# A change to a kernel

A Trainium2 kernel in raw Bass. Each change is traced through the code before it is run; then its result is given, and at the end why.

## The inputs

The reference program's inputs, by name, type and shape:

~~~text
x: float32 [4, 1024, 256]
ctx_768: float32 [4, 77, 192]
mask_BxS2_bk0: bool [4, 77]
L0_xattn_ln_x_g: float32 [192]
L0_xattn_ln_x_b: float32 [192]
L0_xattn_ln_l_g: float32 [256]
L0_xattn_ln_l_b: float32 [256]
L0_xattn_qn_g: float32 [64]
L0_xattn_kn_g: float32 [64]
L0_xattn_Wq: float32 [256, 256]
L0_xattn_Wkv: float32 [512, 192]
L0_xattn_Wlkv: float32 [512, 256]
L0_xattn_Wo: float32 [256, 256]
L0_xattn_bo: float32 [256]
L0_ffn_gate_w: float32 [64, 256]
L0_ffn_gate_bias: float32 [64]
L0_ffn_w_gate: float32 [64, 256, 128]
L0_ffn_w_up: float32 [64, 256, 128]
L0_ffn_w_down: float32 [64, 128, 256]
~~~

## The kernel

This version passes the check below. Parts that the changes do not touch are left out, as marked.

~~~python
from contextlib import ExitStack
import numpy as np
import concourse.bass as bass
from concourse import mybir
F32 = mybir.dt.float32
F32R = mybir.dt.float32r
BF16 = mybir.dt.bfloat16
U32 = mybir.dt.uint32
I32 = mybir.dt.int32
U8 = mybir.dt.uint8
ALU = mybir.AluOpType
ACT = mybir.ActivationFunctionType
AX = mybir.AxisListType
P = 128
B, S, D = 4, 1024, 256
NCTX, DCTX = 77, 192
H, DH = 4, 64
TPB = S // P
QT = 4
QW = QT * P
NKT = TPB + 1
NCP = NCTX + 1
NK = S + NCP
STEPS = [(0, 1), (2, 3), (4, 5), (6, 7), (8,)]
VW = DH + 1
# ... lines 26 to 29 left out
NTOK = B * S
DUMP = CAP
ROW = D + 1 + E
LN_EPS = 1e-5
RMS_EPS = 1e-8
BIG = 1e30
# ... lines 36 to 42 stand in the diff
IDLE = 8.0
class Plan:
    def __init__(self, first, second, keys, route0, route1):
        self.tasks = []
        self.units = []
        self.steps = []
        self.blocks = []
        self.first, self.second, self.keys = first, second, keys
# ... lines 51 to 58 stand in the diff
            if second:
                sides = self.spread(self.mix(self.route_tasks(0), key_tasks), pinned, IDLE)
            else:
                sides = self.last_sides(route)
# ... lines 63 to 83 stand in the diff
        cut = [i for i, t in enumerate(route0) if t[0] == "hn_scale"][0]
# ... lines 85 to 92 stand in the diff
        share = (self.cost(tasks) + sum(self.cost(p) for p in pinned) + first_idle) / len(pinned)
        out, i = [], 0
        for n, p in enumerate(pinned):
            room = share - self.cost(p) - (first_idle if n == 0 else 0.0)
            mine = [("idle", first_idle)] if n == 0 and first_idle else []
            while i < len(tasks) and (room > 0 or n == len(pinned) - 1):
                room -= self.cost(tasks[i:i + 1])
                mine.append(tasks[i])
                i += 1
            out.append(mine)
        return out
    def mix(self, a, b):
        out, i, j, done_a, done_b = [], 0, 0, 0.0, 0.0
        all_a, all_b = max(self.cost(a), 0.1), max(self.cost(b), 0.1)
        while i < len(a) or j < len(b):
            if j >= len(b) or (i < len(a) and done_a / all_a <= done_b / all_b):
                done_a += self.cost(a[i:i + 1])
                out.append(a[i])
                i += 1
            else:
                done_b += self.cost(b[j:j + 1])
                out.append(b[j])
                j += 1
        return out
    def add(self, kind, *args):
        if kind in ("ln_turn", "qk", "v", "q_turn", "k_turn", "max", "max_ctx", "qb", "proj", "hn_turn", "logits",
                    "pos"):
            self.units.append((kind, *args))
        if kind == "scores":
            self.steps.append(args)
            if args[2] == 0:
                self.blocks.append(args[:2])
        self.tasks.append((kind, *args))
    def key_tasks(self):
# ... lines 127 to 133 stand in the diff
                    if j + 1 == NKT:
                        continue
                out.append(t)
                for _ in range(2):
                    if behind:
                        out.append(behind.pop(0))
            if j % 2 == 1 or j == NKT - 1:
                pair = j // 2
                behind += [("rs", pair), ("norm", pair), ("hi", pair), ("lo", pair)]
                for k in range(2 * pair, j + 1):
                    if k < TPB:
                        behind.append(("q_turn", k))
                    behind.append(("k_turn", k))
# ... lines 147 to 186 stand in the diff
            return ctx.enter_context(nc.semaphore(name))
        slot_rows = nc.dram_tensor("slot_rows", [E * CAP, ROW], F32).ap()
        odd_sum = nc.dram_tensor("odd_sum", [NTOK + DUMP, D], F32).ap()
        first_sem = sem("loaded")
        s = {"loaded": first_sem}
        names = ["const_made", "rows_free", "vec_step", "pool_step", "x_loaded", "xres_loaded", "xres_based", "ctx_loaded",
                 "mask_loaded", "mask_made", "stats_done", "z_made", "unit_full", "emptied_act", "emptied_vec",
                 "summed", "normed", "hi_made", "lo_made", "head_copied0", "head_copied1", "head_copied2", "head_copied3", "neg_made", "scores_full", "probs_made",
# ... lines 195 to 206 left out
        with ExitStack() as p2:
            phase2(nc, a, out, slot_rows, odd_sum, s, added, fresh, p2)
def rsqrt(v, link, x, shifted, y, t):
    link(v.tensor_scalar(shifted, x.bitcast(U32), 1, None, ALU.logical_shift_right))
    link(v.tensor_scalar(y.bitcast(I32), shifted, -1.0, float(MAGIC), ALU.mult, ALU.add))
    for _ in range(3):
# ... lines 213 to 218 stand in the diff
    wqkv = sb("wqkv_s", [P, 2, 3 * D])
    wkvx = sb("wkvx_s", [DCTX // 2, 2, 2 * D])
    wo = sb("wo_s", [VW, H, D + 1])
    gate = sb("gate_s", [P, 2, E])
    gate_bias = sb("gate_bias_s", [P, E])
    bo = sb("bo_s", [P, D])
    ln_g, ln_b = sb("ln_g_s", [P, 2]), sb("ln_b_s", [P, 2])
    lx_g, lx_b = sb("lx_g_s", [DCTX // 2, 2]), sb("lx_b_s", [DCTX // 2, 2])
    qk_g = sb("qk_g_s", [P, 2 * DH])
    gam = sb("gam", [P, H, DH])
    ident = sb("ident", [P, P])
# ... lines 230 to 234 left out
    token_id = sb("token_id", [P, TPB])
    K = sb("K", [P, H, NK], F32R)
    Kb = sb("Kb", [VW, H, NK], F32R)
    Kn = sb("Kn", [P, H, NK], F32R)
    V = sb("V", [P, H, NKT, VW])
    Vn = sb("Vn", [P, H, NKT, VW])
    Q = [sb("Q0", [P, H, QW], F32R), sb("Q1", [P, H, QW], F32R)]
    Q1n = sb("Q1n", [P, H, QW], F32R)
    QL = [sb("QL0", [P, H, QT, VW]), sb("QL1", [P, H, QT, VW])]
# ... lines 244 to 247 left out
    xin = sb("xin", [P, TPB, D])
    xctx = sb("xctx", [NCTX, DCTX])
# ... lines 250 to 253 left out
    mask_row = sb("mask_row", [1, 2, QT, NCP], F32R)
    bn = sb("bn", [P, NKT, 6])
    mv = sb("mv", [P, NKT, 2])
    st_v, st_y, st_t, st_r = (sb(n, [P, NKT]) for n in ("st_v", "st_y", "st_t", "st_r"))
    st_i = sb("st_i", [P, NKT], U32)
    ln_s, ln_nb = sb("ln_s", [P, NKT]), sb("ln_nb", [P, NKT])
# ... lines 260 to 262 left out
    sq = sb("sq", [P, 2, 2 * H, DH])
# ... lines 264 to 268 left out
    mx = sb("mx", [P, QT])
# ... lines 270 to 273 left out
    rows = [sb("rows0", [P, QT, ROW]), sb("rows1", [P, QT, ROW])]
# ... lines 275 to 286 left out
    slot_idx = [sb("slot_idx0", [P, QT, 8], U32), sb("slot_idx1", [P, QT, 8], U32)]
    ps_s = ctx.enter_context(nc.psum_tensor("ps_s", [P, 2, 2, QW], F32))
    ps_o = ctx.enter_context(nc.psum_tensor("ps_o", [P, QW], F32))
    ps_u = ctx.enter_context(nc.psum_tensor("ps_u", [P, SIDE, 512], F32))
# ... lines 291 to 295 left out
    with nc.Fori(0, B - 1) as b:
        attend(nc, a, out, slot_rows, odd_sum, s, scattered, filled, main, Plan(True, True, True, True, True), b)
        fresh()
    attend(nc, a, out, slot_rows, odd_sum, s, scattered, filled, main, Plan(True, False, False, True, True), B - 1)
    fresh()
def setup(nc, a, out, slot_rows, s, m):
    with ExitStack() as ctx:
        empty = m["rows"][0][:, 0:2, :]
        ctx.enter_context(nc.allow_non_contiguous_dma(reason="small constants"))
        with nc.Block() as block:
# ... lines 306 to 311 stand in the diff
                    sp.dma_start(dst[:], src).then_inc(s["loaded"], 16)
                sp.dma_start(m["gate_bias"][:], a["gate_bias"].to_broadcast([P, E])).then_inc(s["loaded"], 16)
                sp.dma_start(m["bo"][:], a["bo"].to_broadcast([P, D])).then_inc(s["loaded"], 16)
                sp.dma_start(m["qk_g"][:], a["qk_g"].to_broadcast([P, 2 * DH])).then_inc(s["loaded"], 16)
                sp.wait_ge(s["const_made"], 2)
                sp.dma_start(m["wo"][0:DH, :, 0:D], a["wo"]).then_inc(s["loaded"], 16)
                sp.wait_ge(s["loaded"], 16 * LOADS)
            @block.gpsimd
            def _(pool):
                n = 0
                def link(ins):
                    nonlocal n
                    n += 1
                    ins.then_inc(s["pool_step"], 1)
                    pool.wait_ge(s["pool_step"], n)
                link(pool.memset(m["wo"][:], 0.0))
                pool.memset(m["wo"][DH:VW, :, D:D + 1], 1.0).then_inc(s["const_made"], 2)
# ... lines 329 to 332 left out
                link(pool.memset(m["ident"][:], 0.0))
                link(pool.affine_select(out=m["ident"][:], in_=m["ident"][:], compare_op=ALU.not_equal, fill=1.0,
                                        base=0, pattern=[[-1, P]], channel_multiplier=1))
                link(pool.memset(m["ones"][:], 1.0))
                link(pool.affine_select(out=m["tri"][:], in_=m["ones"][:], compare_op=ALU.is_gt, fill=0.0,
                                        base=0, pattern=[[1, P]], channel_multiplier=-1))
                link(pool.iota(m["slot_base"][:], pattern=[[CAP, E]], base=1, channel_multiplier=0,
                               allow_small_or_imprecise_dtypes=True))
                link(pool.iota(m["group_no"][:], pattern=[[1, G]], base=0, channel_multiplier=0,
# ... lines 342 to 363 stand in the diff
                                           m["qk_g"][:, DH:2 * DH], ALU.mult, ALU.mult)
def attend(nc, a, out, slot_rows, odd_sum, s, scattered, filled, m, plan, b):
    K, Kb, Kn, V, Vn, Q, Q1n, QL, QL1n = (m[n] for n in ("K", "Kb", "Kn", "V", "Vn", "Q", "Q1n", "QL", "QL1n"))
    ps_s, ps_o, ps_u, probs, oT, qbT = (m[n] for n in ("ps_s", "ps_o", "ps_u", "probs", "oT", "qbT"))
    ident, lnT, z, st, raw, sq = (m[n] for n in ("ident", "lnT", "z", "st", "raw", "sq"))
    xin, xres, rows, hnT = (m[n] for n in ("xin", "xres", "rows", "hnT"))
    QUAD_SCATTERS = 16 * QT * TOPK
    def unit_owner(u):
        return "vec" if u[0] in ("max", "max_ctx", "proj", "pos") else "act"
    units, steps, blocks = plan.units, plan.steps, plan.blocks
# ... lines 374 to 380 stand in the diff
        return ps_u[:, unit_no[u] % SIDE, :]
    def wait_full(eng, u):
        eng.wait_ge(s["unit_full"], unit_no[u] + 1)
    def count_empty(u):
        return sum(unit_owner(w) == unit_owner(u) for w in units[:unit_no[u] + 1])
    def wait_empty(eng, u):
        eng.wait_ge(s["emptied_" + unit_owner(u)], count_empty(u))
    def rows_of(j):
        return P if j < TPB else NCTX
    def q_place(j):
        return (Q[0], QL[0], j) if j < QT else (Q1n, QL1n, j - QT)
    x_dram = a["x"].rearrange("(b t p) d -> b p t d", b=B, p=P)
    out_dram = out[0:NTOK, :].rearrange("(b t p) d -> b p t d", b=B, p=P)
    def of_batch(ap, n):
        return ap[n] if isinstance(n, int) else ap[bass.ds(n, 1)][0]
# ... lines 396 to 402 stand in the diff
            for use, i, n in ((plan.first, 0, b), (plan.second, 1, b + 1)):
                if use:
                    n_mask += 2
                    sp.dma_start(m["mask_u8"][:, i:i + 1], of_batch(a["mask_col"], n)).then_inc(s["mask_loaded"], 16)
                    sp.dma_start(m["mask_row8"][:, i, :], of_batch(a["mask_row"], n)).then_inc(s["mask_loaded"], 16)
            def load_residual(x):
                sp.dma_start(xres[:], of_batch(x_dram, b)[:, QT * x:QT * x + QT, :]).then_inc(s["xres_loaded"], 16)
            if plan.route0:
                load_residual(0)
            if plan.keys and not plan.first:
                zero = rows[1][:, 0:2, 0:D]
                sp.dma_start(slot_rows.rearrange("(e p t) r -> p e (t r)", p=P, t=2),
                             rows[0][:, 0:2, :].rearrange("p t r -> p (t r)").unsqueeze(1).to_broadcast(
                                 [P, E, 2 * ROW])).then_inc(filled, 16)
                sp.dma_start(out[NTOK:NTOK + DUMP, :].rearrange("(p t) d -> p t d", t=2), zero).then_inc(filled, 16)
                sp.dma_start(odd_sum.rearrange("(p t) d -> p t d", p=P),
                             rows[1][:, 0:1, 0:D].to_broadcast([P, (NTOK + DUMP) // P, D])).then_inc(filled, 16)
            def copy_head(h):
                for dst, src in ((K[:, h, :], Kn[:, h, :]), (Kb[0:DH, h, :], Kn[0:DH, h, :]),
                                 (V[:, h, :, :], Vn[:, h, :, :]), (Q[1][:, h, :], Q1n[:, h, :]),
                                 (QL[1][:, h, :, :], QL1n[:, h, :, :])):
                    sp.dma_start(dst.bitcast(F32), src.bitcast(F32)).then_inc(s[f"head_copied{h}"], 16)
            def keys_made():
                wait_empty(sp, ("k_turn", NKT - 1))
                sp.wait_ge(s["lo_made"], (NKT + 1) // 2)
            stored = 0
            for t in plan.tasks:
# ... lines 430 to 434 left out
                if t[0] == "o_copy" and t[1] == 1 and plan.second:
                    if t[2] == 0:
                        keys_made()
                    sp.wait_ge(s["values_done"], len(STEPS) * (block_no[t[1:]] + 1))
                    copy_head(t[2])
                if t[0] == "store":
                    stored += 1
                    x = t[1]
                    wait_empty(sp, ("proj", x, QT - 1, H - 1))
                    sp.dma_start(of_batch(out_dram, b)[:, QT * x:QT * x + QT, :], xres[:]).then_inc(s["x2_stored"], 16)
                if t == ("logits", 0, QT - 1):
                    sp.wait_ge(s["x2_stored"], 16)
                    sp.wait_ge(s["hn_made"], QT)
                    load_residual(1)
            if stored:
                sp.wait_ge(s["x2_stored"], 16 * stored)
            if plan.keys and not plan.first:
                sp.wait_ge(filled, 16 * 3)
        @block.gpsimd
        def _(pool):
            n = 0
            def add_bias(x):
                pool.wait_ge(s["xres_loaded"], 16 * (x + 1))
                for j in range(QT):
                    pool.tensor_tensor(xres[:, j, :], xres[:, j, :], m["bo"][:], ALU.add).then_inc(s["xres_based"], 1)
# ... lines 460 to 483 left out
        def _(pe):
# ... lines 485 to 487 left out
            for t in plan.tasks:
# ... lines 489 to 499 left out
                elif kind in ("qk", "v"):
                    j = t[1]
                    rj = rows_of(j)
                    wait_empty(pe, ("ln_turn", j))
                    w = P if j < TPB else DCTX // 2
                    if kind == "qk":
                        dst = bank(t)[0:rj, 0:2 * D] if j < TPB else bank(t)[0:rj, D:2 * D]
                    else:
                        dst = bank(t)[0:rj, 0:D]
                    for c in range(2):
                        if j < TPB:
                            rhs = m["wqkv"][:, c, 0:2 * D] if kind == "qk" else m["wqkv"][:, c, 2 * D:3 * D]
                        else:
                            rhs = m["wkvx"][:, c, 0:D] if kind == "qk" else m["wkvx"][:, c, D:2 * D]
                        i = pe.matmul(dst, lnT[0:w, j % 2, c, 0:rj], rhs, start=(c == 0), stop=(c == 1))
                    i.then_inc(s["unit_full"], 1)
                elif kind in ("q_turn", "k_turn"):
                    j = t[1]
                    rj = rows_of(j)
                    pair = j // 2
                    pe.wait_ge(s["hi_made"], pair + 1)
                    pe.wait_ge(s["lo_made"], pair + 1)
                    h0 = 0 if kind == "q_turn" else H
                    for h in range(H):
                        i = pe.transpose(bank(t)[:, h * P:h * P + rj], st[0:rj, j % 2, h0 + h, :], ident[0:rj, 0:rj])
# ... lines 525 to 555 stand in the diff
                        pe.wait_ge(s["probs_made"], n - 1)
                    for i_kt, kt in enumerate(STEPS[st_]):
                        rk = rows_of(kt)
                        dst = ps_s[0:rk, n % 2, i_kt, :]
                        pe.matmul(dst, K[:, h, kt * P:kt * P + rk], Q[x][:, h, :], start=True, stop=False)
                        i = pe.matmul(dst, Kb[:, h, kt * P:kt * P + rk], qbT[max_no[(x, h)] % 2][:],
                                      start=False, stop=True)
                    i.then_inc(s["scores_full"], 1)
                elif kind == "values":
# ... lines 565 to 569 left out
                    for i_kt, kt in enumerate(STEPS[st_]):
                        rk = rows_of(kt)
                        i = pe.matmul(ps_o[0:VW, :], V[0:rk, h, kt, :], probs[0:rk, n % 2, i_kt, :],
                                      start=(kt == 0), stop=(kt == NKT - 1))
                    i.then_inc(s["values_done"], 1)
                elif kind == "proj":
# ... lines 576 to 588 left out
                elif kind == "logits":
                    n = logit_units.index(t)
                    wait_empty(pe, ("hn_turn",) + t[1:])
                    for c in range(2):
                        i = pe.matmul(bank(t)[:, 0:E], hnT[:, n % 2, c, :], m["gate"][:, c, :],
                                      start=(c == 0), stop=(c == 1))
                    i.then_inc(s["unit_full"], 1)
                elif kind == "pos":
                    n = [u for u in units if u[0] == "pos"].index(t)
                    pe.wait_ge(s["sel_made"], n + 1)
                    for tile in range(QT):
                        dst = bank(t)[:, tile * E:(tile + 1) * E]
# ... lines 601 to 605 left out
        @block.scalar
        def _(act):
            for t in plan.tasks:
                kind = t[0]
                if kind in ("ln_turn", "qk", "v", "q_turn", "k_turn", "qb", "hn_turn", "logits"):
                    wait_full(act, t)
# ... lines 612 to 618 stand in the diff
                    act.activation(z[0:rj, j % 2, 0:w], src, ACT.Identity, scale=m["ln_s"][0:rj, j:j + 1],
                                   bias=m["ln_nb"][0:rj, j:j + 1]).then_inc(s["z_made"], 1)
                elif kind == "ln_turn":
                    j = t[1]
                    rj = rows_of(j)
                    w = P if j < TPB else DCTX // 2
                    g_, b_ = (m["ln_g"], m["ln_b"]) if j < TPB else (m["lx_g"], m["lx_b"])
                    if j >= 2:
                        wait_full(act, ("v", j - 2))
                    for c in range(2):
                        i = act.activation(lnT[0:w, j % 2, c, 0:rj], bank(t)[0:w, c * P:c * P + rj], ACT.Identity,
                                           scale=g_[:, c:c + 1], bias=b_[:, c:c + 1])
                    i.then_inc(s["emptied_act"], 1)
                elif kind == "qk":
                    j = t[1]
                    rj = rows_of(j)
                    h0 = 0 if j < TPB else H
# ... lines 636 to 639 left out
                    src = bank(t)[0:rj, h0 * DH:2 * D]
                    act.activation(raw[0:rj, j % 4, h0:2 * H, :], src, ACT.Copy)
                    act.activation(sq[0:rj, j % 2, h0:2 * H, :], src, ACT.Square).then_inc(s["emptied_act"], 1)
# ... lines 643 to 657 left out
                elif kind == "q_turn":
                    j = t[1]
                    dst, _, at = q_place(j)
# ... lines 661 to 669 left out
                elif kind == "qb":
                    x, h = t[1:]
                    n = max_no[(x, h)]
                    if n >= 2:
                        act.wait_ge(s["scores_full"], step_no[blocks[n - 2] + (len(STEPS) - 1,)] + 1)
                    act.activation(qbT[n % 2][:], bank(t)[0:VW, :], ACT.Copy).then_inc(s["emptied_act"], 1)
                elif kind == "scores":
# ... lines 677 to 684 left out
                    else:
                        act.wait_ge(s["mask_made"], 4 if plan.first and plan.second else 2)
                        act.activation(probs[0:NCTX, n % 2, 0, :], ps_s[0:NCTX, n % 2, 0, :], ACT.Exp,
                                       bias=m["mask_bias"][:, 1 - x:2 - x]).then_inc(s["probs_made"], 1)
                elif kind == "o_copy":
                    x, h = t[1:]
                    n = block_no[(x, h)]
                    act.wait_ge(s["values_done"], len(STEPS) * (n + 1))
                    act.activation(oT[x][:, h, :], ps_o[0:VW, :], ACT.Copy).then_inc(s["o_copied"], 1)
# ... lines 694 to 716 left out
        def _(v):
            n_vec = 0
            def link(ins):
                nonlocal n_vec
                n_vec += 1
                ins.then_inc(s["vec_step"], 1)
                v.wait_ge(s["vec_step"], n_vec)
            made = 0
            for use, i in ((plan.first, 0), (plan.second, 1)):
                if use:
                    v.wait_ge(s["mask_loaded"], 64 if plan.first and plan.second else 32)
                    v.tensor_scalar(m["mask_bias"][:, i:i + 1], m["mask_u8"][:, i:i + 1], BIG, -BIG, ALU.mult,
                                    ALU.add).then_inc(s["mask_made"], 1)
                    v.tensor_scalar(m["mask_row"][:, i, :, 0:NCTX],
                                    m["mask_row8"][:, i, :].unsqueeze(1).to_broadcast([1, QT, NCTX]), BIG, -BIG,
                                    ALU.mult, ALU.add).then_inc(s["mask_made"], 1)
            n_quad = 0
            for t in plan.tasks:
                kind = t[0]
# ... lines 736 to 761 stand in the diff
                    at = 2 * H * (j % 2)
                    v.tensor_reduce(m["rs_v"][:, j // 2 % 2, at:at + 2 * H], sq[:, j % 2, :, :], AX.X, ALU.add
                                    ).then_inc(s["summed"], 1)
                elif kind in ("rs", "norm", "lo"):
                    pair = t[1]
                    n = min(2, NKT - 2 * pair)
# ... lines 768 to 770 left out
                    if kind == "rs":
                        v.wait_ge(s["summed"], min(2 * pair + 2, NKT))
                        link(v.tensor_scalar(r, r, 1.0 / DH, RMS_EPS ** 2, ALU.mult, ALU.max))
                        rsqrt(v, link, r, shifted, y, half)
                    elif kind == "norm":
                        flat = raw[:, a0:a0 + n, :, :].rearrange("p a h d -> p (a h) d")
                        link(v.tensor_tensor(flat, flat, y.unsqueeze(2).to_broadcast([P, nr, DH]), ALU.mult))
                        mine = raw[:, a0:a0 + n, 0:H, :]
                        v.tensor_tensor(mine, mine, m["gam"][:].unsqueeze(1).to_broadcast([P, n, H, DH]), ALU.mult
                                        ).then_inc(s["normed"], 1)
                    else:
                        v.wait_ge(s["hi_made"], pair + 1)
                        if 2 * pair < TPB:
                            _, ql, at = q_place(2 * pair)
                            for i in range(2):
                                v.tensor_tensor(ql[:, :, at + i, 0:DH], raw[:, a0 + i, 0:H, :], st[:, i, 0:H, 0:DH],
                                                ALU.subtract)
                        v.tensor_tensor(st[:, 0:n, H:2 * H, DH:2 * DH], raw[:, a0:a0 + n, H:2 * H, :],
                                        st[:, 0:n, H:2 * H, 0:DH], ALU.subtract).then_inc(s["lo_made"], 1)
                elif kind == "max":
                    x, h, tile, half = t[1:]
                    v.tensor_reduce(m["mp"][:, tile, half:half + 1], bank(t)[:, :], AX.X, ALU.max
                                    ).then_inc(s["emptied_vec"], 1)
                elif kind == "max_ctx":
                    v.tensor_reduce(m["mp"][:, :, 2:3], bank(t)[:, 0:QT * NCP].rearrange("p (q k) -> p q k", q=QT),
                                    AX.X, ALU.max).then_inc(s["emptied_vec"], 1)
                elif kind == "neg":
# ... lines 798 to 804 stand in the diff
                    v.wait_ge(s["xres_based"], QT * x + tile + 1)
                    link(v.reciprocal(m["rden"][:], bank(t)[:, D:D + 1]))
                    i = v.scalar_tensor_tensor(xres[:, tile, :], bank(t)[:, 0:D], m["rden"][:], xres[:, tile, :],
                                               ALU.mult, ALU.add)
                    i.then_inc(s["emptied_vec"], 1)
                    wait_empty(v, t)
                    if h == H - 1:
                        link(v.bn_stats(m["bnC"][:, tile, :], xres[:, tile, :]))
                        link(v.bn_aggr(m["mvC"][:, tile, :], m["bnC"][:, tile, :]))
                elif kind == "hn_scale":
                    if n_quad:
                        v.wait_ge(s["hn_made"], QT * n_quad)
                    link(v.tensor_scalar(m["c_v"][:], m["mvC"][:, :, 1], LN_EPS, None, ALU.add))
                    rsqrt(v, link, m["c_v"][:], m["c_i"][:], m["c_y"][:], m["c_t"][:])
                    v.scalar_tensor_tensor(m["c_nb"][:], m["mvC"][:, :, 0], -1.0, m["c_y"][:], ALU.mult, ALU.mult
                                           ).then_inc(s["hn_scaled"], 1)
                elif kind == "gates":
# ... lines 822 to 826 left out
                    wait_empty(v, ("logits", x, QT - 1))
# ... lines 828 to 900 left out
                    v.scalar_tensor_tensor(m["slot_idx"][x][:], m["k8"][:], -1.0, m["adj"][:], ALU.add, ALU.add
                                           ).then_inc(s["slots_made"], 1)
def phase2(nc, a, out, slot_rows, odd_sum, s, added, fresh, ctx):
    def sb(name, shape, dt=F32):
        return ctx.enter_context(nc.sbuf_tensor(name, shape, dt))
# ... lines 906 to 913 left out
    ident = sb("ident2", [P, P])
# ... lines 915 to 925 left out
    def at(c, it, n=0, k=1):
        return k * (c + n) + (it * (k * RING) if not isinstance(it, int) else 0)
    with nc.Block() as block:
        @block.sync
        def _(sp):
# ... lines 931 to 937 left out
            def reload(c, it):
                sp.wait_ge(s["y_full"], at(c, it, 1 - RING + START))
                sp.wait_ge(s["y_made"], at(c, it, 1 - RING + START))
# ... lines 941 to 945 left out
        def _(pe):
            def turn(c, it):
                pe.wait_ge(s[f"x_in{c % RING}"], 16 * (c // RING + 1) + (it * 16 if not isinstance(it, int) else 0))
                pe.wait_ge(s["turned_copied"], at(c, it, START - 1))
# ... lines 950 to 954 left out
            def gate_up(c, it):
                pe.wait_ge(s[f"w_loaded{c % RING}"], 16 * (c // RING + 1) + (it * 16 if not isinstance(it, int) else 0))
                pe.wait_ge(s["turned_copied"], at(c, it, START + 1))
                pe.wait_ge(s["h_made"], at(c, it, START - 1))
# ... lines 959 to 964 left out
            def down(c, it):
                pe.wait_ge(s["h_made"], at(c, it, START + 1))
                pe.wait_ge(s["y_made"], at(c, it, START - 1))
# ... lines 968 to 985 left out
        def _(act):
            def copy(c, it):
                act.wait_ge(s["rows_turned"], at(c, it, 1))
                act.wait_ge(s["gate_up"], at(c, it, START - 1))
                act.activation(xT[:, c % 2, :, :], ps_x[:, c % 2, :, :], ACT.Copy).then_inc(s["turned_copied"], 1)
            def gate(c, it):
                act.wait_ge(s["gate_up"], at(c, it, START + 1))
                act.wait_ge(s["h_made"], at(c, it, START - 1))
# ... lines 994 to 1004 left out
        def _(v):
            def hidden(c, it):
                v.wait_ge(s["silu_made"], at(c, it, 1))
                v.wait_ge(s["y_full"], at(c, it, START - 1))
                v.tensor_tensor(hid[:, c % 2, :], silu[:, c % 2, :], ps_g[:, c % 2, 1, :], ALU.mult
                                ).then_inc(s["h_made"], 1)
            def weigh(c, it):
                r = c % RING
                v.wait_ge(s["y_full"], at(c, it, START + 1))
                v.wait_ge(s["add_done"], at(c, it, START - RING + 1))
# ... lines 1015 to 1019 left out
                v.tensor_copy(ids[:, r, :].unsqueeze(2), xr[:, r, :, D:D + 1]).then_inc(s["y_made"], 1)
# ... lines 1021 to 1029 left out
        def _(pool):
            def add(c, it):
                r = c % RING
                for t in range(2):
                    pool.indirect_dma_start(
                        out=(out, odd_sum)[c % 2], out_offset=bass.IndirectOffsetOnAxis(ap=ids[:, r, t:t + 1], axis=0),
                        in_=y[:, r, t, :], in_offset=None, bounds_check=NTOK + DUMP - 1, oob_is_err=True,
                        compute_op=ALU.add).then_inc(added[c % 2], 16)
            def step(c, it):
                pool.wait_ge(s["y_made"], at(c, it, START + 1))
# ... lines 1040 to 1042 left out
            pool.memset(ident[:], 0.0).then_inc(s["pool_step"], 1)
# ... lines 1044 to 1047 left out
            for c in range(2):
                pool.wait_ge(s["y_made"], at(c, 0, START + 1))
# ... lines 1050 to 1055 left out
def join(nc, out, odd_sum, s, ctx):
# ... lines 1057 to 1061 left out
    with nc.Block() as block:
        @block.sync
        def _(sp):
            for n in range(PARTS):
                if n >= BUFS:
                    sp.wait_ge(s[f"w_loaded{n % BUFS}"], 16 * (n // BUFS))
                sp.dma_start(even[:, n % BUFS, :, :], out_v[n]).then_inc(s[f"x_in{n % BUFS}"], 16)
                sp.dma_start(odd[:, n % BUFS, :, :], odd_v[n]).then_inc(s[f"x_in{n % BUFS}"], 16)
        @block.vector
        def _(v):
# ... lines 1072 to 1076 left out
        def _(act):
# ... lines 1078 to 1121 left out
~~~

## The check

Each version is built for the chip and then run in the instruction-level simulator with its race detector on. The run must end, and the outputs must be finite and agree with the reference within bounds. A version can fail by a data race, a semaphore race, a deadlock, NaN or inf, wrong values, a read of memory that it has not written, or a refusal by the build. The simulator fills memory that was never written with NaN and refuses most reads of bytes that still belong to an earlier tile.

## Change 1, to the kernel above

~~~diff
--- before.py
+++ after.py
@@ -36,7 +36,7 @@
 MAGIC = 0x5F3759DF
 SIDE = 3
 RING = 8
-COST = {"idle": 8.0, "z": 0.3, "ln_turn": 0.8, "qk": 1.4, "v": 0.9, "rs": 2.6, "norm": 1.8, "hi": 2.0, "lo": 2.2,
+COST = {"idle": 8.0, "lag": 1.5, "z": 0.3, "ln_turn": 0.8, "qk": 1.4, "v": 0.9, "rs": 2.6, "norm": 1.8, "hi": 2.0, "lo": 2.2,
         "q_turn": 0.7, "k_turn": 0.7, "kv_done": 0.0, "max": 0.7, "max_ctx": 0.9, "neg": 0.5, "qb": 0.6,
         "proj": 1.0, "store": 0.0, "hn_scale": 2.6, "hn": 0.4, "hn_turn": 0.6, "logits": 0.6, "gates": 3.8,
         "groups": 3.2, "best": 3.5, "pos": 0.8, "slots": 2.0, "weights": 2.5, "scatter": 0.0}
@@ -51,8 +51,8 @@
         self.route0, self.route1 = route0, route1
         key_tasks = self.key_tasks() if keys else []
         route = self.route_tasks(1) if route1 else []
+        todo = []
         if first:
-            self.maxes(1, 0)
             if keys:
                 self.add("stats")
             pinned = [self.max_tasks(1, h) for h in range(1, H)] + [self.max_tasks(0, 0) if second else []]
@@ -63,21 +63,20 @@
                 route = sides.pop()
             for h in range(H):
                 if h == H - 1 and second:
-                    self.block(1, h, sides[h] + pinned[h])
+                    todo.append((1, h, sides[h] + pinned[h]))
                 else:
-                    self.block(1, h, self.mix(sides[h], pinned[h]))
+                    todo.append((1, h, self.mix(sides[h], pinned[h])))
         else:
-            for t in [("stats",)] + key_tasks:
+            for t in key_tasks + self.max_tasks(0, 0):
                 self.add(*t)
-            self.maxes(0, 0)
         if second:
-            pinned = [self.max_tasks(0, h) for h in range(1, H)] + [[]]
+            pinned = [self.max_tasks(0, h) for h in range(1, H)] + [self.max_tasks(2, 0)]
             sides = self.spread(route, pinned, 0.0)
-            for h in range(H):
-                self.block(0, h, self.mix(sides[h], pinned[h]))
-        else:
-            for t in route:
-                self.add(*t)
+            todo += [(0, h, self.mix(sides[h], pinned[h])) for h in range(H)]
+            route = []
+        self.attention(todo)
+        for t in route:
+            self.add(*t)
     def last_sides(self, route1):
         route0 = self.route_tasks(0)
         proj = [[t for t in route1 if t[0] == "proj" and t[3] == h] for h in range(H)]
@@ -85,8 +84,8 @@
         cut2 = route0.index(("logits", 0, QT - 1)) + 1
         rest = route0[cut2:]
         n = len(rest) // 2
-        return [route0[:cut], route0[cut:cut2], self.mix(proj[0] + proj[1], rest[:n]), self.mix(proj[2], rest[n:]),
-                proj[3] + [t for t in route1 if t[0] != "proj"]]
+        return [route0[:cut], route0[cut:cut2], self.mix(proj[0], rest[:n]) + proj[1],
+                self.mix(rest[n:], []) + proj[2], proj[3] + [t for t in route1 if t[0] != "proj"]]
     def cost(self, tasks):
         return sum(COST[t[0]] for t in tasks)
     def spread(self, tasks, pinned, first_idle):
@@ -127,7 +126,7 @@
         out = [("z", 0), ("z", 1), ("ln_turn", 0)]
         behind = []
         for j in range(NKT):
-            for t in (("qk", j), ("v", j), ("ln_turn", j + 1)):
+            for t in (("ln_turn", j + 1), ("qk", j), ("v", j)):
                 if t[0] == "ln_turn":
                     if j + 2 < NKT:
                         out.append(("z", j + 2))
@@ -147,40 +146,38 @@
         return out + behind + [("kv_done",)]
     def max_tasks(self, x, h):
         out = [("max", x, h, t, half) for t in range(QT) for half in range(2)]
-        return out + [("max_ctx", x, h), ("neg", x, h), ("qb", x, h)]
-    def maxes(self, x, h):
-        for t in self.max_tasks(x, h):
-            self.add(*t)
+        return out + [("max_ctx", x, h), ("neg", x, h), ("lag",), ("qb", x, h)]
     def route_tasks(self, x):
         out = [("proj", x, t, h) for t in range(QT) for h in range(H)]
         out += [("store", x), ("hn_scale", x), ("hn", x, 0)]
         for t in range(QT):
-            out.append(("hn_turn", x, t))
             if t + 1 < QT:
                 out.append(("hn", x, t + 1))
-            out.append(("logits", x, t))
+            out.append(("hn_turn", x, t))
+            if t:
+                out.append(("logits", x, t - 1))
+        out.append(("logits", x, QT - 1))
         return out + [("gates", x), ("groups", x), ("best", x), ("pos", x), ("slots", x), ("weights", x),
                       ("scatter", x)]
-    def block(self, x, h, side):
-        side = list(side)
-        n = len(STEPS)
-        self.add("scores", x, h, 0)
-        slots = 2 * n - 1
-        at = 0
-        whole, done = self.cost(side), 0.0
-        for s in range(n):
+    def attention(self, todo):
+        order = [(x, h, s) for x, h, _ in todo for s in range(len(STEPS))]
+        self.add("scores", *order[0])
+        for n, (x, h, s) in enumerate(order):
+            if s == 0:
+                side = list(todo[n // len(STEPS)][2])
+                whole, done, at = self.cost(side), 0.0, 0
+                slots = 2 * len(STEPS) - 2
             for kind in ("scores", "values"):
-                if kind == "scores":
-                    if s + 1 >= n:
-                        continue
-                    self.add("scores", x, h, s + 1)
-                else:
+                if kind == "values":
                     self.add("values", x, h, s)
+                elif n + 1 < len(order):
+                    self.add("scores", *order[n + 1])
                 at += 1
-                while side and (at == slots or done < whole * at / slots):
+                while side and (at >= slots or done < whole * at / slots):
                     done += self.cost(side[:1])
                     self.add(*side.pop(0))
-        self.add("o_copy", x, h)
+            if s == len(STEPS) - 1:
+                self.add("o_copy", x, h)
 def build(nc, a, out):
     with ExitStack() as ctx:
         def sem(name):
@@ -213,6 +210,27 @@
         link(v.scalar_tensor_tensor(t, y, -0.5, y, ALU.mult, ALU.mult))
         link(v.tensor_tensor(t, t, x, ALU.mult))
         link(v.scalar_tensor_tensor(y, t, 1.5, y, ALU.add, ALU.mult))
+def layernorm_stats(v, link, s, m):
+    v.wait_ge(s["x_loaded"], 16)
+    v.wait_ge(s["ctx_loaded"], 16)
+    for j in range(NKT):
+        src = m["xin"][:, j, :] if j < TPB else m["xctx"][:]
+        i = v.bn_stats(m["bn"][0:(P, NCTX)[j == TPB], j, :], src)
+    link(i)
+    for j in range(NKT):
+        i = v.bn_aggr(m["mv"][0:(P, NCTX)[j == TPB], j, :], m["bn"][0:(P, NCTX)[j == TPB], j, :])
+    link(i)
+    mean, var = m["mv"][:, :, 0], m["mv"][:, :, 1]
+    link(v.tensor_scalar(m["st_v"][:], var, LN_EPS, None, ALU.add))
+    rsqrt(v, link, m["st_v"][:], m["st_i"][:], m["ln_s"][:], m["st_t"][:])
+    lat = slice(0, TPB)
+    link(v.tensor_tensor(m["st_v"][:, lat], m["ln_s"][:, lat], m["ln_s"][:, lat], ALU.mult))
+    link(v.tensor_tensor(m["st_v"][:, lat], m["st_v"][:, lat], var[:, lat], ALU.mult))
+    link(v.tensor_scalar(m["st_v"][:, lat], m["st_v"][:, lat], LN_EPS, None, ALU.add))
+    rsqrt(v, link, m["st_v"][:, lat], m["st_i"][:, lat], m["st_r"][:, lat], m["st_t"][:, lat])
+    link(v.tensor_tensor(m["ln_s"][:, lat], m["ln_s"][:, lat], m["st_r"][:, lat], ALU.mult))
+    v.scalar_tensor_tensor(m["ln_nb"][:], mean, -1.0, m["ln_s"][:], ALU.mult, ALU.mult
+                           ).then_inc(s["stats_done"], 1)
 def phase1(nc, a, out, slot_rows, odd_sum, s, scattered, filled, fresh, ctx):
     def sb(name, shape, dt=F32):
         return ctx.enter_context(nc.sbuf_tensor(name, shape, dt))
@@ -306,6 +324,9 @@
             LOADS = 11
             @block.sync
             def _(sp):
+                sp.dma_start(m["xin"][:], a["x"].rearrange("(b t p) d -> b p t d", b=B, p=P)[0]
+                             ).then_inc(s["x_loaded"], 16)
+                sp.dma_start(m["xctx"][:], a["ctx"][0]).then_inc(s["ctx_loaded"], 16)
                 for dst, src in ((m["wqkv"], a["wqkv"]), (m["wkvx"], a["wkvx"]), (m["gate"], a["gate"]),
                                  (m["ln_g"], a["ln_g"]), (m["ln_b"], a["ln_b"]), (m["lx_g"], a["lx_g"]),
                                  (m["lx_b"], a["lx_b"])):
@@ -342,22 +363,29 @@
                                allow_small_or_imprecise_dtypes=True))
                 link(pool.iota(m["token_id"][:], pattern=[[P, TPB]], base=0, channel_multiplier=1,
                                allow_small_or_imprecise_dtypes=True))
+                link(pool.memset(m["rows"][1][:], 0.0))
+                link(pool.memset(m["slot_idx"][1][:], 1 << 20))
+                link(pool.memset(m["Kb"][DH:VW, :, :].bitcast(F32), 1.0))
+                link(pool.memset(m["Kn"][:, :, NK - 1:NK].bitcast(F32), 0.0))
             @block.vector
             def _(v):
                 v.memset(m["one_row"][:].bitcast(F32), 1.0)
-                v.memset(m["Kb"][DH:VW, :, :].bitcast(F32), 1.0)
                 v.memset(m["V"][:], 1.0)
                 v.memset(m["Vn"][:], 1.0)
-                v.memset(m["mv"][:], 1.0)
                 v.memset(m["raw"][:], 1.0)
-                v.memset(m["sq"][:], 1.0)
                 v.memset(m["carry"][:], 0.0)
                 v.memset(m["QL1n"][:], 0.0)
-                v.memset(m["rows"][1][:], 0.0)
-                v.memset(m["slot_idx"][1][:], 1 << 20)
-                v.memset(m["Kn"][:].bitcast(F32), 0.0)
                 v.memset(m["K"][:, :, NK - 1:NK].bitcast(F32), 0.0)
                 v.memset(m["mask_row"][:].bitcast(F32), -BIG)
+                v.memset(m["sq"][:], 1.0)
+                n_vec = 0
+                def link(ins):
+                    nonlocal n_vec
+                    n_vec += 1
+                    ins.then_inc(s["vec_step"], 1)
+                    v.wait_ge(s["vec_step"], n_vec)
+                link(v.memset(m["mv"][:], 1.0))
+                layernorm_stats(v, link, s, m)
                 v.wait_ge(s["loaded"], 16 * LOADS)
                 for h in range(H):
                     v.scalar_tensor_tensor(m["gam"][:, h, :], m["qk_g"][:, 0:DH], DH ** -0.5,
@@ -374,7 +402,8 @@
     unit_no = {u: i for i, u in enumerate(units)}
     step_no = {u: i for i, u in enumerate(steps)}
     block_no = {u: i for i, u in enumerate(blocks)}
-    max_no = {u: i for i, u in enumerate([t[1:] for t in plan.tasks if t[0] == "qb"])}
+    neg_no = {u: i for i, u in enumerate([t[1:] for t in plan.tasks if t[0] == "qb"])}
+    max_no = {u: i for i, u in enumerate(([(1, 0)] if plan.first else []) + list(neg_no))}
     proj_units = [u for u in units if u[0] == "proj"]
     logit_units = [u for u in units if u[0] == "logits"]
     def bank(u):
@@ -396,7 +425,7 @@
     with nc.Block() as block:
         @block.sync
         def _(sp):
-            if plan.keys:
+            if plan.keys and plan.first:
                 sp.dma_start(xin[:], of_batch(x_dram, b + 1)).then_inc(s["x_loaded"], 16)
                 sp.dma_start(m["xctx"][:], of_batch(a["ctx"], b + 1)).then_inc(s["ctx_loaded"], 16)
             n_mask = 0
@@ -525,31 +554,35 @@
                     i.then_inc(s["unit_full"], 1)
                 elif kind in ("max", "max_ctx", "qb"):
                     x, h = t[1:3]
-                    keys = K if x == 1 else Kn
+                    keys, quad = (Kn, 0) if x == 0 else (K, 1)
+                    ctx = 0 if x == 1 else 1
+                    if x == 2:
+                        pe.wait_ge(s["head_copied0"], 16 * 5)
                     if x == 0:
                         wait_empty(pe, ("k_turn", NKT - 1))
                     if kind == "max":
                         tile, half = t[3:5]
-                        i = pe.matmul(bank(t)[:, :], Q[x][:, h, tile * P:(tile + 1) * P],
+                        i = pe.matmul(bank(t)[:, :], Q[quad][:, h, tile * P:(tile + 1) * P],
                                       keys[:, h, half * 512:(half + 1) * 512], start=True, stop=True)
                     elif kind == "max_ctx":
                         pe.wait_ge(s["mask_made"], 4 if plan.first and plan.second else 2)
                         pe.matmul(bank(t)[:, 0:QT * NCP], m["one_row"][:],
-                                  m["mask_row"][:, 1 - x, :, :].rearrange("o q k -> o (q k)"), start=True, stop=False,
+                                  m["mask_row"][:, ctx, :, :].rearrange("o q k -> o (q k)"), start=True, stop=False,
                                   skip_group_check=True)
                         for tile in range(QT):
                             i = pe.matmul(bank(t)[:, tile * NCP:(tile + 1) * NCP],
-                                          Q[x][:, h, tile * P:(tile + 1) * P], keys[:, h, S:NK],
+                                          Q[quad][:, h, tile * P:(tile + 1) * P], keys[:, h, S:NK],
                                           start=False, stop=(tile == QT - 1), skip_group_check=True)
                     else:
-                        pe.wait_ge(s["neg_made"], max_no[(x, h)] + 1)
+                        pe.wait_ge(s["neg_made"], neg_no[(x, h)] + 1)
                         for tile in range(QT):
-                            i = pe.transpose(bank(t)[0:VW, tile * P:(tile + 1) * P], QL[x][:, h, tile, :], ident[:])
+                            i = pe.transpose(bank(t)[0:VW, tile * P:(tile + 1) * P], QL[quad][:, h, tile, :], ident[:])
                     i.then_inc(s["unit_full"], 1)
                 elif kind == "scores":
                     x, h, st_ = t[1:]
                     n = step_no[t[1:]]
-                    wait_empty(pe, ("qb", x, h))
+                    if (x, h) in neg_no:
+                        wait_empty(pe, ("qb", x, h))
                     if x == 0:
                         pe.wait_ge(s[f"head_copied{h}"], 16 * 5)
                     if n >= 2:
@@ -612,7 +645,8 @@
                 if kind == "z":
                     j = t[1]
                     rj, w = rows_of(j), (D if j < TPB else DCTX)
-                    act.wait_ge(s["stats_done"], 1)
+                    if plan.first:
+                        act.wait_ge(s["stats_done"], 1)
                     if j >= 2:
                         wait_full(act, ("ln_turn", j - 2))
                     src = xin[:, j, :] if j < TPB else m["xctx"][:]
@@ -736,26 +770,7 @@
                 if kind in ("max", "max_ctx", "proj", "pos"):
                     wait_full(v, t)
                 if kind == "stats":
-                    v.wait_ge(s["x_loaded"], 16)
-                    v.wait_ge(s["ctx_loaded"], 16)
-                    for j in range(NKT):
-                        src = xin[:, j, :] if j < TPB else m["xctx"][:]
-                        i = v.bn_stats(m["bn"][0:rows_of(j), j, :], src)
-                    link(i)
-                    for j in range(NKT):
-                        i = v.bn_aggr(m["mv"][0:rows_of(j), j, :], m["bn"][0:rows_of(j), j, :])
-                    link(i)
-                    mean, var = m["mv"][:, :, 0], m["mv"][:, :, 1]
-                    link(v.tensor_scalar(m["st_v"][:], var, LN_EPS, None, ALU.add))
-                    rsqrt(v, link, m["st_v"][:], m["st_i"][:], m["ln_s"][:], m["st_t"][:])
-                    lat = slice(0, TPB)
-                    link(v.tensor_tensor(m["st_v"][:, lat], m["ln_s"][:, lat], m["ln_s"][:, lat], ALU.mult))
-                    link(v.tensor_tensor(m["st_v"][:, lat], m["st_v"][:, lat], var[:, lat], ALU.mult))
-                    link(v.tensor_scalar(m["st_v"][:, lat], m["st_v"][:, lat], LN_EPS, None, ALU.add))
-                    rsqrt(v, link, m["st_v"][:, lat], m["st_i"][:, lat], m["st_r"][:, lat], m["st_t"][:, lat])
-                    link(v.tensor_tensor(m["ln_s"][:, lat], m["ln_s"][:, lat], m["st_r"][:, lat], ALU.mult))
-                    v.scalar_tensor_tensor(m["ln_nb"][:], mean, -1.0, m["ln_s"][:], ALU.mult, ALU.mult
-                                           ).then_inc(s["stats_done"], 1)
+                    layernorm_stats(v, link, s, m)
                 elif kind == "v":
                     j = t[1]
                     wait_empty(v, ("qk", j))
@@ -798,7 +813,7 @@
                     x, h = t[1:]
                     wait_empty(v, ("max_ctx", x, h))
                     link(v.tensor_reduce(m["mx"][:], m["mp"][:], AX.X, ALU.max))
-                    v.tensor_scalar(QL[x][:, h, :, DH:VW], m["mx"][:].unsqueeze(2), -1.0, None, ALU.mult
+                    v.tensor_scalar(QL[1 if x else 0][:, h, :, DH:VW], m["mx"][:].unsqueeze(2), -1.0, None, ALU.mult
                                     ).then_inc(s["neg_made"], 1)
                 elif kind == "proj":
                     x, tile, h = t[1:]
~~~

### Trace

1. Hunks in order.
 - `COST` gains `"lag"`.
 - `Plan` collects blocks in `todo`, adds `max_tasks(2, 0)` to the last block, and drops `maxes(1, 0)` and the first plan's `stats`.
 - `last_sides`, `key_tasks` and `route_tasks` are reordered.
 - `block` becomes `attention`, one pipeline over all blocks (`ps_s`, `ps_o`, `probs`).
 - `layernorm_stats` is a helper, called from `setup` too.
 - `setup` loads `xin` and `xctx`, moves memsets to Pool, and clears only the last column of `Kn`.
 - `max_no` is split into `neg_no` and `max_no`.
 - PE takes x == 2 (K, `Q[1]`, `QL[1]`, waiting `head_copied0`). `scores` waits for `qb` conditionally, and `z` waits for stats only under `plan.first`.

2. `lag`. Do engines choke on it? The printed chains compare kinds, and `add` puts it in neither `units` nor `steps`; only `cost` looks it up, and the entry exists. "idle" is already such a kind. Closed.

3. `attention` indices. `slots` = 2*5-2 = 8.
 - Each step makes two increments of `at`. After `values` of s = 3, `at` is 8, and `at >= slots` drains the whole side.
 - `scores(next, 0)` is added at s = 4, after the side.
 - So `qb` of the next block, pinned in this side, precedes it in every queue. For (1,3) the side is `sides[3] + pinned[3]`, so `qb(0,0)` precedes `scores(0,0,0)`.
 - On the last block `n + 1 < len(order)` is false and no score is added.

4. Does the overlap between blocks break `ps_s` or `ps_o`?
 - Score n = 5 is issued before values 4, and its wait is `probs_made >= n - 1` = 4: exps 0 to 3 done. Slot 1 was last used by step 3. Correct.
 - ScalarE runs exp 5, then `o_copy`, which waits `values_done` 5; PE issues values 4 without waiting for `o_copy`. PE score 6 waits `probs_made` 5, which exp 4 gives. No cycle.
 - `values(next, 0)` comes after `o_copy` in task order. Its wait on `o_copied` is in lines 565 to 569, left out and unchanged.

5. Does `scores(0,0,0)` waiting `head_copied0 >= 80` hang before `values(1,3,4)`? Sync copies head 0 at `o_copy(1,0)`, after `keys_made()` and `values_done >= 5`. `keys_made` needs the last `k_turn` and the `lo`s, which sit in the sides of blocks (1,0) to (1,3), drained by step 3 of (1,3). Those wait on neither head copies nor later tasks. Closed.

6. `qbT` slots in the main plan. `neg_no` order is (1,1),(1,2),(1,3),(0,0)..(0,3),(2,0).
 - `max_no` puts (1,0) at 0, so (2,0) is 8, slot 0. The next attend reads (1,0), slot 0.
 - ScalarE waits for `blocks[6]` = (0,2), last step, the previous user of slot 0.
 - In the plan without `first`, (2,0) is 4, slot 0, waiting for `blocks[2]` = (0,2).
 - `neg_no` of (2,0) is 7 there or 4 here, matching the `neg_made` count.
 - `scores(1,0)` skips the wait since (1,0) is not in `neg_no`. Its data comes from the earlier Block, like `gam`, which also crosses a Block without a semaphore.

7. Who writes what (2,0) reads? `K`, `Q[1]` and `QL[1]` head 0 arrive by `copy_head(0)`, five DMAs of 16 = 80, and PE waits `16 * 5`. The Trainium skill (DMA page) states that only the full count means landed. Five DMAs share the semaphore, but 80 is the full total, so no partial sum can pass.
 - Does `neg(2,0)` race the DMA writing `QL[1]` column DH? `neg` waits on `max_ctx` emptied, behind `unit_full`, behind PE's wait. Ordered.
 - The next overwrite of head 0 comes after values of (1,0) in the next attend.
 - Mask: `ctx` is 1 for x = 2, the row of batch b + 1, whose keys K then holds. For x = 1 it is 0, as before.

8. Key order: z0, z1, ln_turn0, z2, ln_turn1, qk0, v0, z3, ln_turn2.
 - z(j+2) waits for ln_turn(j) full, earlier. ln_turn(j+1) waits for v(j-1) full, earlier; ln_turn2 waits v0.
 - `lnT` slot 1 is written by ln_turn1 while qk0 reads slot 0.
 - Last trip, j = 8: `continue` skips ln_turn 9.
 - `behind` holds eight tasks per pair against up to twelve pops per two trips, so lo0 lands in trip 2, before qk4 reuses `raw[0]`.
 - Ring units are emptied at their own task, so a unit three back is always earlier.

9. Route order: hn1, hn_turn0, hn2, hn_turn1, logits0, hn3, hn_turn2, logits1. `hnT` has two slots; hn_turn2 needs logits0 read, and it is earlier. The ScalarE wait is left out. `last_sides`: proj of h = 0, 1, 2 sit in blocks 2, 2, 3, all after `o_copy(1,h)`, and h = 3 after the attention.

10. Setup stats. `xin` has its own `x_loaded`, `xctx` its own `ctx_loaded`, one DMA of 16 each, both waited. `mv` is linked before `bn_aggr`. The z of the first plan reads `ln_s` and `ln_nb` in a later Block, with no `stats_done` needed. Does a leftover `vec_step` spoil the first plan's links? The `fresh()` between them would be in lines 291 to 295, left out; the printed ones follow each attend. `pool_step` already starts from zero in setup, so clearing there is the evident use; not decided by printed lines.

11. `Kn` clear. Columns 0 to 1023 come from k_turn 0 to 7, 1024 to 1100 from j = 8 with 77 rows; column 1101 is `NK - 1`, cleared by Pool. The transpose gives 128 partitions, since `st` holds both halves. Pool memsets touch SBUF only, and `Kb` starts at partition 64. `rows[1]` and `slot_idx[1]` keep their values, linked, before the fill.

12. Last increments. `emptied_act` of `qb(2,0)` and setup's `stats_done` may be waited by nobody before a clear. The final `o_copied` of (0,3) shows no printed waiter either, and the Block end must already order plain writes such as `gam`. No new fault is shown.

13. Forecast. Every new wait points to an earlier task and each slot count agrees. The riskiest access is `neg(2,0)` writing `QL[1]` over the copied head; `pe.wait_ge(s["head_copied0"], 16 * 5)` closes it. The remaining doubt is the left-out clearing after setup. A pass is expected.

Verdict before the run: it passes the check (chance of passing: 85 in 100).

### Result

The version passed the check.

## Why change 1 passed

A near version deadlocked:

~~~text
DeadlockException: Deadlock detected!
simulate(): machine quiescent with 37 timeline(s) still parked — deadlock:
  core 0 I-1043: parked on SemWait { wait: SyncWait { sync_type: semaphore, id: 114, ant_name: Some("emptied_act"), wait_mode: sem_ge_imm, wait_value: Some(3), wait_reg: None }, receive_overhead_ns: 7 }
  core 0 I-1342: parked on SemWait { wait: SyncWait { sync_type: semaphore, id: 96, ant_name: Some("barrier_Pool_Activation_PE_DVE_SP_gather"), wait_mode: sem_ge_imm, wait_value: Some(4), wait_reg: None }, receive_overhead_ns: 8 }
[cut]
~~~

From that version to this one (the hunks that bear on the fault; 2 others are left out):

~~~diff
--- before.py
+++ after.py
@@ -211,4 +211,25 @@
         link(v.tensor_tensor(t, t, x, ALU.mult))
         link(v.scalar_tensor_tensor(y, t, 1.5, y, ALU.add, ALU.mult))
+def layernorm_stats(v, link, s, m):
+    v.wait_ge(s["x_loaded"], 16)
+    v.wait_ge(s["ctx_loaded"], 16)
+    for j in range(NKT):
+        src = m["xin"][:, j, :] if j < TPB else m["xctx"][:]
+        i = v.bn_stats(m["bn"][0:(P, NCTX)[j == TPB], j, :], src)
+    link(i)
+    for j in range(NKT):
+        i = v.bn_aggr(m["mv"][0:(P, NCTX)[j == TPB], j, :], m["bn"][0:(P, NCTX)[j == TPB], j, :])
+    link(i)
+    mean, var = m["mv"][:, :, 0], m["mv"][:, :, 1]
+    link(v.tensor_scalar(m["st_v"][:], var, LN_EPS, None, ALU.add))
+    rsqrt(v, link, m["st_v"][:], m["st_i"][:], m["ln_s"][:], m["st_t"][:])
+    lat = slice(0, TPB)
+    link(v.tensor_tensor(m["st_v"][:, lat], m["ln_s"][:, lat], m["ln_s"][:, lat], ALU.mult))
+    link(v.tensor_tensor(m["st_v"][:, lat], m["st_v"][:, lat], var[:, lat], ALU.mult))
+    link(v.tensor_scalar(m["st_v"][:, lat], m["st_v"][:, lat], LN_EPS, None, ALU.add))
+    rsqrt(v, link, m["st_v"][:, lat], m["st_i"][:, lat], m["st_r"][:, lat], m["st_t"][:, lat])
+    link(v.tensor_tensor(m["ln_s"][:, lat], m["ln_s"][:, lat], m["st_r"][:, lat], ALU.mult))
+    v.scalar_tensor_tensor(m["ln_nb"][:], mean, -1.0, m["ln_s"][:], ALU.mult, ALU.mult
+                           ).then_inc(s["stats_done"], 1)
 def phase1(nc, a, out, slot_rows, odd_sum, s, scattered, filled, fresh, ctx):
     def sb(name, shape, dt=F32):
@@ -304,4 +325,7 @@
             @block.sync
             def _(sp):
+                sp.dma_start(m["xin"][:], a["x"].rearrange("(b t p) d -> b p t d", b=B, p=P)[0]
+                             ).then_inc(s["x_loaded"], 16)
+                sp.dma_start(m["xctx"][:], a["ctx"][0]).then_inc(s["ctx_loaded"], 16)
                 for dst, src in ((m["wqkv"], a["wqkv"]), (m["wkvx"], a["wkvx"]), (m["gate"], a["gate"]),
                                  (m["ln_g"], a["ln_g"]), (m["ln_b"], a["ln_b"]), (m["lx_g"], a["lx_g"]),
@@ -340,20 +364,27 @@
                 link(pool.iota(m["token_id"][:], pattern=[[P, TPB]], base=0, channel_multiplier=1,
                                allow_small_or_imprecise_dtypes=True))
+                link(pool.memset(m["rows"][1][:], 0.0))
+                link(pool.memset(m["slot_idx"][1][:], 1 << 20))
+                link(pool.memset(m["Kb"][DH:VW, :, :].bitcast(F32), 1.0))
+                link(pool.memset(m["Kn"][:, :, NK - 1:NK].bitcast(F32), 0.0))
             @block.vector
             def _(v):
                 v.memset(m["one_row"][:].bitcast(F32), 1.0)
-                v.memset(m["Kb"][DH:VW, :, :].bitcast(F32), 1.0)
                 v.memset(m["V"][:], 1.0)
                 v.memset(m["Vn"][:], 1.0)
-                v.memset(m["mv"][:], 1.0)
                 v.memset(m["raw"][:], 1.0)
-                v.memset(m["sq"][:], 1.0)
                 v.memset(m["carry"][:], 0.0)
                 v.memset(m["QL1n"][:], 0.0)
-                v.memset(m["rows"][1][:], 0.0)
-                v.memset(m["slot_idx"][1][:], 1 << 20)
-                v.memset(m["Kn"][:].bitcast(F32), 0.0)
                 v.memset(m["K"][:, :, NK - 1:NK].bitcast(F32), 0.0)
                 v.memset(m["mask_row"][:].bitcast(F32), -BIG)
+                v.memset(m["sq"][:], 1.0)
+                n_vec = 0
+                def link(ins):
+                    nonlocal n_vec
+                    n_vec += 1
+                    ins.then_inc(s["vec_step"], 1)
+                    v.wait_ge(s["vec_step"], n_vec)
+                link(v.memset(m["mv"][:], 1.0))
+                layernorm_stats(v, link, s, m)
                 v.wait_ge(s["loaded"], 16 * LOADS)
                 for h in range(H):
@@ -615,5 +646,6 @@
                     j = t[1]
                     rj, w = rows_of(j), (D if j < TPB else DCTX)
-                    act.wait_ge(s["stats_done"], 1)
+                    if plan.first:
+                        act.wait_ge(s["stats_done"], 1)
                     if j >= 2:
                         wait_full(act, ("ln_turn", j - 2))
~~~

The easiest place to break is the first plan, the one without `first`. The change drops its `stats` task: `[("stats",)] + key_tasks` becomes `key_tasks + self.max_tasks(0, 0)`. Its `z` tasks still need `ln_s` and `ln_nb`.

Two edits deal with that. `layernorm_stats(v, link, s, m)` runs in `setup`, on `xin` and `xctx` loaded there. In the plan, `if plan.first:` now guards `act.wait_ge(s["stats_done"], 1)`. The earlier Block therefore supplies the values, and the later one waits for no increment that it lacks.

The near version had the shortened task list but neither edit. In its first plan no task increments `stats_done`, so ScalarE would stop at z 0.

The message fits. Unit order is ln_turn 0, ln_turn 1, qk 0, all owned by ScalarE, so `wait_empty(v, ("qk", j))` for j = 0 asks `emptied_act` >= 3, the value printed. I-1043 is likely VectorE at its first `v` task. The barrier wait for 4 is likely an engine already at the Block's end. The `stats_done` wait itself is not in the uncut part.

The rule comes from the code: a semaphore wait needs an increment that some instruction issues and that is not cleared before the wait. In the kernel before the change, the first plan's own `stats` task met that wait.

On a chip. No chip run of this version is shown, and a pass in the simulator leaves that open.

The trace in hindsight. The forecast was right. Step 10 comes nearest to the deciding place: it says the first plan's z reads `ln_s` and `ln_nb` in a later Block, "with no `stats_done` needed". It orders the data but does not say that the shortened plan has no increment of `stats_done` left, so that an unguarded wait would hang once `stats_done` is cleared after `setup`. Step 13 ranks `neg(2,0)` as the riskiest access instead.

The pass settles, for the simulator, step 10's doubt over clearing `vec_step` after `setup`, and step 12's doubt over last increments that no printed line waits for. Step 10 guessed from left-out lines there; steps 4 and 9 left the `o_copied` wait and ScalarE's `hnT` wait to such lines.

To carry over. When a change removes a producing task from one plan of a kernel built from several task lists, check every wait on that task's semaphore in that plan. Where nothing else raises that semaphore after its last clear, either the wait goes too, here with an earlier Block supplying the data, or it is never met.
